# A change to a kernel

A Trainium2 kernel in raw Bass. Each change is traced through the code before it is run; then its result is given, and at the end why.

## The inputs

From the reference program:

~~~python
kernel_name = 'mk_conv_seq_d4_conv_nhwc256_r2_e030a0'
~~~

The reference program's inputs, by name, type and shape:

~~~text
x: float32 [4, 64, 128, 128]
L0_conv_w1: float32 [16, 64]
L0_conv_bn1_gamma: float32 [16]
L0_conv_bn1_beta: float32 [16]
L0_conv_bn1_mean: float32 [16]
L0_conv_bn1_var: float32 [16]
L0_conv_x_min: float32 [16, 4]
L0_conv_x_max: float32 [16, 4]
L0_conv_y_min: float32 [16, 4]
L0_conv_y_max: float32 [16, 4]
L0_conv_bn2_gamma: float32 [64]
L0_conv_bn2_beta: float32 [64]
L0_conv_bn2_mean: float32 [64]
L0_conv_bn2_var: float32 [64]
L1_conv_ln1_w: float32 [4, 64]
L1_conv_ln1_b: float32 [4, 64]
L1_conv_ln2_w: float32 [4, 64]
L1_conv_ln2_b: float32 [4, 64]
L1_conv_w1: float32 [4, 2, 64, 64]
L1_conv_w2: float32 [4, 2, 64, 64]
L1_conv_b1: float32 [4, 2, 64]
L1_conv_b2: float32 [4, 2, 64]
L1_conv_mlp_w1: float32 [4, 64, 256]
L1_conv_mlp_b1: float32 [4, 256]
L1_conv_mlp_w2: float32 [4, 256, 64]
L1_conv_mlp_b2: float32 [4, 64]
L2_conv_w1: float32 [16, 64]
L2_conv_bn1_gamma: float32 [16]
L2_conv_bn1_beta: float32 [16]
L2_conv_bn1_mean: float32 [16]
L2_conv_bn1_var: float32 [16]
L2_conv_x_min: float32 [16, 4]
L2_conv_x_max: float32 [16, 4]
L2_conv_y_min: float32 [16, 4]
L2_conv_y_max: float32 [16, 4]
L2_conv_bn2_gamma: float32 [64]
L2_conv_bn2_beta: float32 [64]
L2_conv_bn2_mean: float32 [64]
L2_conv_bn2_var: float32 [64]
L3_conv_w1: float32 [16, 64]
L3_conv_bn1_gamma: float32 [16]
L3_conv_bn1_beta: float32 [16]
L3_conv_bn1_mean: float32 [16]
L3_conv_bn1_var: float32 [16]
L3_conv_x_min: float32 [16, 4]
L3_conv_x_max: float32 [16, 4]
L3_conv_y_min: float32 [16, 4]
L3_conv_y_max: float32 [16, 4]
L3_conv_bn2_gamma: float32 [64]
L3_conv_bn2_beta: float32 [64]
L3_conv_bn2_mean: float32 [64]
L3_conv_bn2_var: float32 [64]
~~~

## The kernel

This version passes the check below. Parts that the changes do not touch are left out, as marked.

~~~python
from contextlib import ExitStack
import numpy as np
import concourse.bass as bass
from concourse import mybir
F32 = mybir.dt.float32
F16 = mybir.dt.float16
I32 = mybir.dt.int32
ALU = mybir.AluOpType
ACT = mybir.ActivationFunctionType
AX = mybir.AxisListType
P = 128
B, C = 4, 64
# ... lines 13 to 57 left out
def chain(eng, sem, count, ins):
    count[0] += 1
    ins.then_inc(sem, 1)
    eng.wait_ge(sem, count[0])
# ... lines 62 to 69 left out
def box_layer(nc, layer, const, w, turns, src, dst, zd, s_par, s_z_out):
    tag = f"box{layer}"
    par_before, z_before = layer * 16 * N_PAR, layer * 16 * UNITS // 4
    with ExitStack() as ctx:
        def sb(name, shape):
            return ctx.enter_context(nc.sbuf_tensor(f"{tag}_{name}", shape, F32))
# ... lines 76 to 105 left out
        s_step, s_sqrt, s_var = (sem(x) for x in ("step", "sqrt", "var"))
# ... lines 107 to 133 left out
        with nc.Block() as block:
# ... lines 135 to 178 left out
            def _(pool):
# ... lines 180 to 192 left out
                def make_raw(i, u):
                    if not is_first_group(i):
                        pool.wait_ge(s_taps, i * 3 + u - 2)
                    for axis in range(2):
                        e = edges[:, axis, :, bass.ds((i * 3 + u) * NB, NB)]
                        d = delta[:, axis, None, None, :].broadcast_to([P, 2, NB, P])
                        ins = nc.gpsimd.tensor_tensor(raw[:, u, 2 * axis:2 * axis + 2], d,
                                                      e[:, :, :, None].broadcast_to([P, 2, NB, P]), ALU.add)
# ... lines 201 to 216 left out
            def _(dve):
                n = [0]
                V = nc.vector
                def make_taps(i, u, part):
# ... lines 221 to 225 left out
                    elif part == 1:
# ... lines 227 to 234 left out
                V.tensor_scalar(inv1[:], bn1r[:, 1, :], BN1_EPS, None, ALU.add).then_inc(s_var1, 1)
                dve.wait_ge(s_sqrt1, 1)
                chain(dve, s_step, n, V.reciprocal(inv1[:], inv1[:]))
                chain(dve, s_step, n, V.tensor_tensor(inv1[:], inv1[:], bn1r[:, 0, :], ALU.mult))
# ... lines 239 to 242 left out
                V.tensor_scalar(inv1c[:], bn1c[:, 0:1], BN1_EPS, None, ALU.add).then_inc(s_var, 1)
                dve.wait_ge(s_sqrt, 1)
                chain(dve, s_step, n, V.reciprocal(inv1c[:], inv1c[:]))
                chain(dve, s_step, n, V.tensor_tensor(inv1c[:], inv1c[:], bn1c[:, 1:2], ALU.mult))
                chain(dve, s_step, n, V.tensor_tensor(bias1[:, 0:1], inv1c[:], bn1c[:, 2:3], ALU.mult))
                V.tensor_tensor(bias1[:, 1:2], bn1c[:, 3:4], bias1[:, 0:1], ALU.subtract).then_inc(s_bias1, 1)
                def second_bn():
                    dve.wait_ge(s_par, par_before + 16 * N_PAR)
                    V.tensor_scalar(t2[:, 0, :], bn2[:, 3, :], BN2_EPS, None, ALU.add).then_inc(s_var, 1)
                    dve.wait_ge(s_sqrt, 2)
                    chain(dve, s_step, n, V.reciprocal(t2[:, 0, :], t2[:, 0, :]))
                    chain(dve, s_step, n, V.tensor_tensor(t2[:, 0, :], t2[:, 0, :], bn2[:, 0, :], ALU.mult))
                    V.tensor_tensor(bias2, t2[:, 0, :], bn2[:, 2, :], ALU.mult)
                    V.tensor_tensor(t2[:, 1, :], edges[:, 0, 0, :], edges[:, 0, 1, :], ALU.subtract)
                    chain(dve, s_step, n, V.tensor_tensor(t2[:, 2, :], edges[:, 1, 0, :], edges[:, 1, 1, :],
                                                          ALU.subtract))
                    V.tensor_tensor(bias2, bn2[:, 1, :], bias2, ALU.subtract)
                    chain(dve, s_step, n, V.tensor_tensor(t2[:, 1, :], t2[:, 1, :], t2[:, 2, :], ALU.mult))
                    chain(dve, s_step, n, V.reciprocal(t2[:, 2, :], t2[:, 1, :]))
# ... lines 262 to 264 left out
                for t in range(0, UNITS, 2):
# ... lines 266 to 268 left out
                    V.tensor_scalar(zs[:, t % 4, :], banks[z_banks[t % 4]][:], bias1[:, 1:2], None, ALU.add
# ... lines 270 to 280 left out
                def group(i):
                    for l in range(steps(i)):
# ... lines 283 to 288 left out
                        V.tensor_tensor(summed[:, l % 2], pre[:, l % 2], res, ALU.add).then_inc(s_sum, 1)
# ... lines 290 to 294 left out
            def _(act):
# ... lines 296 to 334 left out
                def group(i):
                    for l in range(steps(i)):
# ... lines 337 to 344 left out
                        elif not is_first_group(i):
# ... lines 346 to 349 left out
            def _(pe):
# ... lines 351 to 359 left out
                def first(i, l):
# ... lines 361 to 363 left out
                    elif b == 0:
# ... lines 365 to 396 left out
        clear(nc, [s_par1, s_par_c, s_var1, s_sqrt1, s_w1, s_bias1, s_step, s_sqrt, s_var, s_z_mm, s_z_dve, s_z_act]
# ... lines 398 to 400 left out
def box_rows(nc, layer, const, w, src, dst, zd, s_par, s_z_out):
# ... lines 402 to 404 left out
    with ExitStack() as ctx:
        def sb(name, shape):
            return ctx.enter_context(nc.sbuf_tensor(f"{tag}_{name}", shape, F32))
# ... lines 408 to 435 left out
        s_step, s_sqrt, s_var = (sem(n) for n in ("step", "sqrt", "var"))
# ... lines 437 to 445 left out
        with nc.Block() as block:
# ... lines 447 to 473 left out
            def _(pool):
# ... lines 475 to 487 left out
                def make_raw(k):
                    if k >= 2:
                        pool.wait_ge(s_taps, k - 1)
                    for axis in range(2):
                        e = edges[:, axis, :, k * NB:(k + 1) * NB]
                        d = delta[:, axis, None, None, :].broadcast_to([P, 2, NB, P])
                        ins = nc.gpsimd.tensor_tensor(raw[:, k % 2, 2 * axis:2 * axis + 2], d,
                                                      e[:, :, :, None].broadcast_to([P, 2, NB, P]), ALU.add)
# ... lines 496 to 506 left out
            def _(dve):
# ... lines 508 to 522 left out
                V.tensor_scalar(inv1[:], bn1r[:, 1, :], BN1_EPS, None, ALU.add).then_inc(s_var1, 1)
                dve.wait_ge(s_sqrt1, 1)
                chain(dve, s_step, n, V.reciprocal(inv1[:], inv1[:]))
                chain(dve, s_step, n, V.tensor_tensor(inv1[:], inv1[:], bn1r[:, 0, :], ALU.mult))
# ... lines 527 to 530 left out
                V.tensor_scalar(inv1c[:], bn1c[:, 0:1], BN1_EPS, None, ALU.add).then_inc(s_var, 1)
                dve.wait_ge(s_sqrt, 1)
                chain(dve, s_step, n, V.reciprocal(inv1c[:], inv1c[:]))
                chain(dve, s_step, n, V.tensor_tensor(inv1c[:], inv1c[:], bn1c[:, 1:2], ALU.mult))
                chain(dve, s_step, n, V.tensor_tensor(bias1[:, 0:1], inv1c[:], bn1c[:, 2:3], ALU.mult))
                V.tensor_tensor(bias1[:, 1:2], bn1c[:, 3:4], bias1[:, 0:1], ALU.subtract).then_inc(s_bias1, 1)
                def second_bn():
                    dve.wait_ge(s_par, par_before + 16 * N_PAR)
                    V.tensor_scalar(t2[:, 0, :], bn2[:, 3, :], BN2_EPS, None, ALU.add).then_inc(s_var, 1)
                    dve.wait_ge(s_sqrt, 2)
                    chain(dve, s_step, n, V.reciprocal(t2[:, 0, :], t2[:, 0, :]))
                    chain(dve, s_step, n, V.tensor_tensor(t2[:, 0, :], t2[:, 0, :], bn2[:, 0, :], ALU.mult))
                    V.tensor_tensor(bias2, t2[:, 0, :], bn2[:, 2, :], ALU.mult)
                    V.tensor_tensor(t2[:, 1, :], edges[:, 0, 0, :], edges[:, 0, 1, :], ALU.subtract)
                    chain(dve, s_step, n, V.tensor_tensor(t2[:, 2, :], edges[:, 1, 0, :], edges[:, 1, 1, :],
                                                          ALU.subtract))
                    V.tensor_tensor(bias2, bn2[:, 1, :], bias2, ALU.subtract)
                    chain(dve, s_step, n, V.tensor_tensor(t2[:, 1, :], t2[:, 1, :], t2[:, 2, :], ALU.mult))
                    chain(dve, s_step, n, V.reciprocal(t2[:, 2, :], t2[:, 1, :]))
                    V.tensor_tensor(scale2, t2[:, 0, :], t2[:, 2, :], ALU.mult).then_inc(s_bn2, 1)
                def z_out(t):
# ... lines 552 to 554 left out
                    V.tensor_scalar(zs[:, t % 4], banks[z_banks[t % 2]][:], bias1[:, 1:2], None, ALU.add
# ... lines 556 to 574 left out
                for s in range(STEPS):
# ... lines 576 to 578 left out
                    V.tensor_tensor(summed[:, s % 2], pre[:, s % 2], res, ALU.add).then_inc(s_sum, 1)
# ... lines 580 to 677 left out
                    for j in range(NB):
                        mm = nc.tensor.matmul(banks[2 + s % 3][:, j * P:(j + 1) * P], taps[:, k % 3, 1, j, :],
                                              half1[:, s % 2, j, :], start=True, stop=True)
                    mm.then_inc(s_f2, 1)
                first(0)
                for s in range(STEPS):
                    if s + 1 < STEPS:
                        first(s + 1)
                    second(s)
        clear(nc, [s_par1, s_par_c, s_var1, s_sqrt1, s_w1, s_bias1, s_step, s_sqrt, s_var, s_turn, s_rows_dve, s_rows_act,
                   s_z_mm, s_z_dve, s_z_act] + s_image + s_z_ld
                  + [s_raw, s_clip, s_taps, s_bn2, s_f1, s_h1, s_f2, s_pre, s_sum, s_relu] + s_out)
        nc.all_engine_barrier()
GROUPS_K = (K + 2) // 3
GROUP_STEPS = 3 * B
N_PAR = 4 + 4 + 3
N_CHUNK = 17
GROUPS = C // 4
HB = 8
BLOCKS = P // HB
SH = 2 * HB
LOADS = 4
# ... lines 700 to 706 stand in the diff
ROOT_STEPS = 12
def image_of(n):
    return n // 8 * 2 + n % 2
def layer_of(n):
    return n // 2 % L
def fresh(n):
    return n < 0 or layer_of(n) == L - 1
# ... lines 714 to 722 stand in the diff
    if slot <= SPECTRUM_SLOT:
        return U_FORWARD + 4 * (slot - FORWARD_SLOT)
    if slot <= BACKWARD_SLOT:
        return min(U_SPECTRUM + slot - SPECTRUM_SLOT, U_BACKWARD)
    if slot <= NEXT_SLOTS[0]:
        return U_BACKWARD + 4 * (slot - BACKWARD_SLOT)
    return U_NEXT + sum(slot > s for s in NEXT_SLOTS)
def parts_in(q, s):
    return range(parts_before(4 * q + s), parts_before(4 * q + s + 1))
def chunk(i):
    return 1 if i == 0 else 4
def first_kw(i):
    return HALF if i == 0 else 4 * (i - 1)
def strip_row(k, u):
    return 112 - SH * k if u else SH * k
def block_row(q):
    return strip_row(q // 4, q // 2 % 2) + q % 2 * HB
def strip_pieces(k, u):
    if not u:
        return [(0, SH * k, SH)]
    return [(0, 113 - SH * k, SH)] if k else [(0, 113, SH - 1), (SH - 1, HALF, 1)]
def has_second(number):
    return 0 <= number < SETS * RUNS
def has_first(number):
    return 0 <= number < SETS * RUNS
FIRST_ROOT, END_ROOT = -7, SETS * RUNS - 1
def strips_of(r):
    if (r + 1) % SETS:
        order = ((1, 0, 3), (2, 0, 2), (1, 1, 1), (2, 1, 0))
    else:
        order = ((2, 0, 2), (1, 0, 1), (1, 1, 1), (2, 1, 0))
    return [(kind, u, lag) for kind, u, lag in order if (has_second(r + 1) if kind == 1 else has_first(r + 7))]
def strips_at(n, q):
# ... lines 756 to 761 stand in the diff
def root_step(nc, dve, step, n, view, j):
    V = nc.vector
    total, total_sq, v, r = (view(q) for q in range(4))
    if j:
        dve.wait_ge(step, n[0])
    if j == 0:
        ins = V.scalar_tensor_tensor(out=v, in0=total, scalar=-1.0 / (C * C), in1=total, op0=ALU.mult, op1=ALU.mult)
    elif j == 1:
        ins = V.scalar_tensor_tensor(out=v, in0=total_sq, scalar=1.0 / C, in1=v, op0=ALU.mult, op1=ALU.add)
    elif j == 2:
        ins = V.tensor_scalar(v, v, 0.0, LN_EPS, ALU.max, ALU.add)
    elif j == 3:
        ins = V.tensor_scalar(r.bitcast(I32), v.bitcast(I32), 1, None, ALU.logical_shift_right)
    elif j == 4:
        ins = V.tensor_scalar(r.bitcast(I32), r.bitcast(I32), -1.0, float(RSQRT_GUESS), ALU.mult, ALU.add)
    elif j in (5, 9):
        ins = V.tensor_tensor(total, r, r, ALU.mult)
    elif j == 6:
        ins = V.tensor_tensor(total, total, v, ALU.mult)
    elif j == 7:
        ins = V.scalar_tensor_tensor(out=total, in0=total, scalar=-10.0 / 3.0, in1=total, op0=ALU.add, op1=ALU.mult)
    elif j == 8:
        ins = V.scalar_tensor_tensor(out=r, in0=total, scalar=5.0, in1=r, op0=ALU.add, op1=ALU.mult)
    elif j == 10:
        ins = V.scalar_tensor_tensor(out=total, in0=total, scalar=-0.5 * CUBIC ** 3, in1=v, op0=ALU.mult, op1=ALU.mult)
    else:
        ins = V.scalar_tensor_tensor(out=r, in0=total, scalar=1.5 * CUBIC, in1=r, op0=ALU.add, op1=ALU.mult)
    n[0] += 1
    return ins.then_inc(step, 1)
def afno_layers(nc, const, w, src, dst):
    with ExitStack() as ctx:
        def sb(name, shape, dtype=F32):
            return ctx.enter_context(nc.sbuf_tensor(f"a_{name}", shape, dtype))
        def sem(name):
            s = ctx.enter_context(nc.semaphore(f"a_{name}"))
            sems.append(s)
            return s
        def psum(name, cols=BANK):
            return ctx.enter_context(nc.psum_tensor(f"a_{name}", [P, cols], F32))
        sems = []
        wide = psum("wide", 2 * BANK)
        turned, result = psum("turned"), psum("result")
        bank = [psum(f"bank{i}") for i in range(4)]
        x = sb("x", [P, P, C])
        y = [sb(f"y{i}", [P, C, P]) for i in range(2)]
        g = sb("g", [P, KW, 2, C])
        iy = g[:].rearrange("p k r c -> p (k r c)")[:, 0:C * P].rearrange("p (h c) -> p h c", c=C)
# ... lines 809 to 815 stand in the diff
        xf = sb("xf", [P, BANK])
        o1 = sb("o1", [P, BANK])
        o2 = sb("o2", [P, 3, 4, 2, C])
        mag = sb("mag", [P, 2, 4, 2, C])
        ends = sb("ends", [P, 2, 2, C])
        stat = sb("stat", [P, 4, SETS, 2, 2 * SH])
        ident, dft_w, dft_h, dft_hi, idft_e, idft_o, sym_e, sym_o = (
            sb(n, [P, P]) for n in ("ident", "dft_w", "dft_h", "dft_hi", "idft_e", "idft_o", "sym_e", "sym_o"))
        mix1_fold, mix2 = sb("mix1_fold", [P, L, P]), sb("mix2", [P, L, P])
        mix1_b, mix1_b0 = sb("mix1_b", [P, L]), sb("mix1_b0", [P, L])
        mix2_b = sb("mix2_b", [P, L, 2 * C])
        up_fold, up_b, up_b2 = sb("up_fold", [P, L, HID]), sb("up_b", [P, L, HC]), sb("up_b2", [P, L, HC])
        down, down_b = sb("down", [P, L, HC, C]), sb("down_b", [P, L])
        ln1, ln2 = sb("ln1", [P, L, 2]), sb("ln2", [P, L, 2])
        room = hidden[:].rearrange("p r j q -> p (r j q)")
        mix1, mix1_s = (room[:, i * L * P:(i + 1) * L * P].rearrange("p (l q) -> p l q", l=L) for i in range(2))
        up, up_s = (room[:, (2 + 2 * i) * L * P:(4 + 2 * i) * L * P].rearrange("p (l q) -> p l q", l=L) for i in range(2))
        centre = room[:, 6 * L * P:6 * L * P + P]
        s_const, s_wscaled, s_wfold, s_wready = (sem(n) for n in ("const", "wscaled", "wfold", "wready"))
        s_w = [sem(f"w{i}") for i in range(L)]
        s_raw = [sem(f"raw{i}") for i in range(2)]
        s_spill, s_reload = [sem(f"spill{i}") for i in range(8)], [sem(f"reload{i}") for i in range(8)]
        s_stage_out = [sem(f"stage_out{i}") for i in range(2)]
        s_stage = sem("stage")
        s_step, s_act_step = sem("step"), sem("act_step")
        s_sq, s_sq_read, s_root, s_y, s_fold = (sem(n) for n in ("sq", "sq_read", "root", "y", "fold"))
        s_zero, s_fw, s_g_dve, s_g_act = (sem(n) for n in ("zero", "fw", "g_dve", "g_act"))
        s_fh, s_xf, s_mix1, s_o1, s_mix2, s_o2 = (sem(n) for n in ("fh", "xf", "mix1", "o1", "mix2", "o2"))
        s_mag, s_top, s_masked, s_sym, s_ends = (sem(n) for n in ("mag", "top", "masked", "sym", "ends"))
        s_ih, s_iy = sem("ih"), [sem("iy_dve"), sem("iy_act")]
        s_iw, s_odd, s_even, s_x, s_x_up = (sem(n) for n in ("iw", "odd", "even", "x", "x_up"))
        s_y2, s_tr, s_yc, s_up, s_hid, s_down, s_delta, s_back, s_res = (
            sem(n) for n in ("y2", "tr", "yc", "up", "hid", "down", "delta", "back", "res"))
        def four(a):
# ... lines 850 to 855 stand in the diff
            i = fresh_count(n)
            return 16 * (SETS * i + k + 1 + (i + 1 if u else 0))
        def strip_of(n, k, u):
            row = strip_row(k, u)
            return stage[:, u] if fresh(n) else x[:, row:row + SH]
        def copy_spectrum(i, copy, negate, eng, step, count):
            ps, cs = four(bank[i % 4]), slice(4 * i, 4 * i + 4)
            re, im = ps[:, :, 0:KW].rearrange("p c k -> p k c"), ps[:, :, KW:P].rearrange("p c k -> p k c")
            copy(g[HALF:P, 1:KW - 1, 0, cs], im[HALF:P])
            chain(eng, step, count, negate(g[HALF:P, :, 1, cs], re[HALF:P]))
            copy(g[0:HALF + 1, :, 0, cs], re[0:HALF + 1])
            return copy(g[0:HALF + 1, 1:KW - 1, 1, cs], im[0:HALF + 1])
        def periods():
            for n in range(-2, RUNS + 1):
                for q in range(BLOCKS if n < RUNS else 2):
                    yield n, q
        def parts(n, q, s, inverse, forward, spectrum, backward):
            for u in parts_in(q, s):
                if u < U_FORWARD:
                    if 0 <= n < RUNS:
                        inverse(n, INVERSES // 2 + u)
                elif 0 <= n + 1 < RUNS:
                    if u < U_SPECTRUM:
                        forward(n + 1, u - U_FORWARD)
                    elif u < U_BACKWARD:
                        spectrum(n + 1, u - U_SPECTRUM)
                    elif u < U_NEXT:
                        backward(n + 1, u - U_BACKWARD)
                    else:
                        inverse(n + 1, u - U_NEXT)
        with nc.Block() as block:
            @block.sync
            def _(sp):
# ... lines 889 to 894 left out
                def spill(n, k, u):
                    row = strip_row(k, u)
                    sp.wait_ge(s_res, BLOCKS * n + 4 * k + 2 * u + 2)
# ... lines 898 to 900 left out
                def store_stage(n, k, u):
                    sp.wait_ge(s_stage, 2 * (SETS * fresh_count(n) + k) + u + 1)
                    for a, h, m in strip_pieces(k, u):
                        sp.dma_start(dst[image_of(n + 2)][:, h:h + m], stage[:, u, a:a + m]).then_inc(s_stage_out[u], 16)
                def reload(n, k, u):
                    row = strip_row(k, u)
                    if n >= 1:
                        sp.wait_ge(s_spill[2 * k + u], spilled(k, u, n - 1))
                        if not fresh(n - 1) and has_first(SETS * (n + 1) + k):
                            sp.wait_ge(s_y, 2 * (SETS * (n + 1) + k) + u + 1)
# ... lines 911 to 920 left out
                for n, q in periods():
                    if q == 0 and n >= 0 and n + 2 < RUNS and fresh(n):
                        load_raw(n)
                    if q % 4 == 3 and 0 <= n < RUNS:
                        spill(n, q // 4, 0)
                    if q % 4 == 3 and n + 2 < RUNS and fresh(n):
                        store_stage(n, q // 4, 0)
                    if q % 4 == 3:
                        m, k = (n, q // 4 - 1) if q >= 4 else (n - 1, SETS - 1)
                        if 0 <= m + 1 < RUNS:
                            for u in range(2):
                                reload(m + 1, k, u)
                    if q % 4 == 0:
                        m, k = (n, q // 4 - 1) if q else (n - 1, SETS - 1)
                        if -2 <= m and m + 2 < RUNS and fresh(m):
                            store_stage(m, k, 1)
                    if q % 4 == 1:
                        m, k = (n, q // 4 - 1) if q > 1 else (n - 1, SETS - 1)
                        if 0 <= m < RUNS:
                            spill(m, k, 1)
                for k in range(SETS):
                    for u in range(2):
                        sp.wait_ge(s_spill[2 * k + u], spilled(k, u, RUNS - 1))
            @block.gpsimd
            def _(pool):
                G = nc.gpsimd
                def inverse(n, j):
# ... lines 948 to 950 left out
                    if j == 0:
                        G.tensor_tensor(x[:, P - 1:P], x[:, P - 1:P], odd[:, HB - 1:HB], ALU.add)
                    G.tensor_tensor(x[:, lo:lo + m], x[:, lo:lo + m], odd[:, 0:m], ALU.subtract).then_inc(s_x_up, 1)
                def other(n, i):
                    pass
                def normalise(i):
                    if i % 4 == 0:
                        pool.wait_ge(s_root, i // 4 - 1 - FIRST_ROOT + 1)
                    if i >= 2:
                        pool.wait_ge(s_tr, i - 1)
                    row, r = block_row(i % BLOCKS), (i // 4 - 1) % SETS
                    r = stat[:, 3, r, 0, i % 4 * HB:(i % 4 + 1) * HB]
                    G.tensor_tensor(rows(y2[:, i % 2]), x[:, row:row + HB], r[:, :, None].broadcast_to([P, HB, C]),
                                    ALU.mult).then_inc(s_y2, 1)
                def next_y(n, k, u):
                    number = SETS * (n + 2) + k
                    pool.wait_ge(s_root, number - 7 - FIRST_ROOT + 1)
# ... lines 968 to 971 left out
                    std = stat[:, 3, (number - 7) % SETS, 1, u * SH:(u + 1) * SH][:, None, :]
                    to = upper[:] if u else y[n % 2][:, :, SH * k:SH * k + SH]
                    G.tensor_tensor(to, strip_of(n, k, u).rearrange("p h c -> p c h"), std.broadcast_to([P, C, SH]),
                                    ALU.mult).then_inc(s_y, 1)
                def fold(n, k, half):
                    number, m = SETS * (n + 2) + k, SH if k else SH - 1
                    yn, here = y[n % 2], slice(113 - SH * k, 113 - SH * k + m)
                    mirrored = slice(P - here.start, P - here.stop, -1)
                    if half == 0:
                        pool.wait_ge(s_y, 2 * number + 2)
                        if k == 0:
                            G.tensor_copy(yn[:, :, HALF:HALF + 1], upper[:, :, SH - 1:SH])
                        G.tensor_tensor(yn[:, :, here], yn[:, :, mirrored], upper[:, :, 0:m], ALU.subtract)
                    else:
                        G.tensor_tensor(yn[:, :, mirrored], yn[:, :, mirrored], upper[:, :, 0:m], ALU.add
                                        ).then_inc(s_fold, 1)
                def spectrum(n, t):
                    for j in ((t - 3,) if t < N_CHUNK + 1 else (t - 3, t - 2)):
                        if 0 <= j < N_CHUNK:
                            masked(n, j)
                def masked(n, j):
                    before, mask = N_CHUNK * n, mag[:, j % 2, :, 0]
# ... lines 994 to 1002 left out
                    ins.then_inc(s_masked, 1)
                for n, q in periods():
                    Q = BLOCKS * n + q
                    m, k = (n, q // 4 - 1) if q >= 4 else (n - 1, SETS - 1)
                    comes = -2 <= m and m + 2 < RUNS
                    for s in range(4):
                        parts(n, q, s, inverse, other, spectrum, other)
                        if s == 0 and 0 <= Q + 2 < BLOCKS * RUNS:
                            normalise(Q + 2)
# ... lines 1012 to 1018 left out
            def _(dve):
                count = [0]
# ... lines 1021 to 1028 left out
                for l in range(L):
# ... lines 1030 to 1032 left out
                    V.scalar_tensor_tensor(out=mix1_b0[:, l:l + 1], in0=bank[l][:, P + HID:P + HID + 1], scalar=float(P),
                                           in1=mix1_b[:, l:l + 1], op0=ALU.mult, op1=ALU.add)
                    V.tensor_tensor(up_b2[:, l], bank[l][:, P + HID + 1:P + HID + 1 + HC], up_b[:, l], ALU.add
                                    ).then_inc(s_wready, 1)
                def inverse(n, j):
# ... lines 1038 to 1043 left out
                    V.tensor_tensor(x[:, here], ev, x[:, here], ALU.add)
                    V.tensor_tensor(x[:, lo:lo + m], ev[:, ::-1][:, 0:m], x[:, lo:lo + m], ALU.add).then_inc(s_even, 1)
# ... lines 1046 to 1048 left out
                    V.tensor_tensor(x[:, row], od[:, 0:m][:, ::-1], x[:, row], ALU.add).then_inc(s_x, 1)
                def forward(n, i):
                    if i % 2 == 0:
# ... lines 1052 to 1058 left out
                        copy_spectrum(i, V.tensor_copy, lambda o, a: V.tensor_scalar(o, a, -1.0, None, ALU.mult),
                                      dve, s_step, count).then_inc(s_g_dve, 1)
                def spectrum(n, t):
                    m1, before = y[n % 2], N_CHUNK * n
# ... lines 1063 to 1067 left out
                    if 0 <= j < N_CHUNK:
                        k = chunk(j)
                        dve.wait_ge(s_mix2, before + j + 1)
                        if j >= 3:
                            dve.wait_ge(s_masked, before + j - 2)
                        V.tensor_tensor(o2[:, j % 3, 0:k].rearrange("p k r c -> p k (r c)"), four(bank[3])[:, 0:k],
                                        mix2_b[:, layer_of(n), None, :].broadcast_to([P, k, P]), ALU.add
# ... lines 1075 to 1079 left out
                    for j in ((t - 3,) if t < N_CHUNK + 1 else (t - 3, t - 2)):
                        if 0 <= j < N_CHUNK:
                            masks(n, j)
                def masks(n, j):
                    before = N_CHUNK * n
                    k, top = chunk(j), mag[:, j % 2, :, 0]
                    dve.wait_ge(s_mag, before + j + 1)
                    V.tensor_tensor(top[:, 0:k], top[:, 0:k], mag[:, j % 2, 0:k, 1], ALU.max).then_inc(s_top, 1)
# ... lines 1088 to 1090 left out
                    if i % 2 == 0:
                        dve.wait_ge(s_ih, GROUPS * n + i + 1)
                        V.tensor_copy(iy[:, :, 4 * i:4 * i + 4], four(bank[i % 4]).rearrange("p c h -> p h c")
                                      ).then_inc(s_iy[0], 1)
                def residual(i):
                    row = block_row(i % BLOCKS)
                    dve.wait_ge(s_back, i + 1)
                    V.tensor_tensor(x[:, row:row + HB], rows(turned), x[:, row:row + HB], ALU.add).then_inc(s_res, 1)
                def sum_up(r, kind, u):
                    if kind == 1:
                        n, k = divmod(r + 1, SETS)
                        dve.wait_ge((s_x, s_x_up)[u], INVERSES * n + 2 * k + 2)
                        row = strip_row(k, u)
                        strip = x[:, row:row + SH]
                    else:
                        n, k = divmod(r + 7, SETS)
                        n -= 2
                        if fresh(n):
                            dve.wait_ge(s_stage, 2 * (SETS * fresh_count(n) + k) + u + 1)
                        else:
                            dve.wait_ge(s_res, BLOCKS * n + 4 * k + 2 * u + 2)
                        strip = strip_of(n, k, u)
# ... lines 1113 to 1131 stand in the diff
                    if 0 <= Q - 2 < BLOCKS * RUNS:
# ... lines 1133 to 1143 stand in the diff
                count = [0]
                with nc.allow_non_contiguous_dma("small weights"):
                    act.dma_start(centre, const[CENTRE]).then_inc(s_const, 16)
                    for l in range(L):
                        loads = []
                        for t, n in ((mix1, "w1"), (mix2, "w2")):
                            for i in range(2):
                                for j in range(2):
                                    loads.append((t[i * C:(i + 1) * C, l, j * C:(j + 1) * C], w[n][l, (i + j) % 2]))
                        for t, n in ((ln1, "ln1"), (ln2, "ln2")):
                            for i in range(2):
                                loads.append((t[i * C:(i + 1) * C, l, 0:1], w[n + "_w"][l].rearrange("(c a) -> c a", a=1)))
                            loads.append((t[0:C, l, 1:2], w[n + "_b"][l].rearrange("(c a) -> c a", a=1)))
                        loads.append((mix1_b[:, l:l + 1], w["b1"][l].rearrange("r (c a) -> (r c) a", a=1)))
                        loads.append((mix2_b[:, l], w["b2"][l].rearrange("r c -> (r c)").partition_broadcast(P)))
                        for i in range(2):
                            loads.append((up[i * C:(i + 1) * C, l], w["mlp_w1"][l]))
                        loads.append((up_b[:, l], w["mlp_b1"][l].rearrange("(j p) -> p j", p=P)))
                        loads.append((down[:, l], w["mlp_w2"][l].rearrange("(j p) c -> p j c", p=P)))
                        for i in range(2):
                            loads.append((down_b[i * C:(i + 1) * C, l:l + 1], w["mlp_b2"][l].rearrange("(c a) -> c a", a=1)))
                        assert len(loads) == N_WLOAD
                        for o, i in loads:
                            act.dma_start(o, i).then_inc(s_w[l], 16)
                def inverse(n, j):
                    act.wait_ge(s_iw, INVERSES * n + j + 1)
                    act.wait_ge(s_x_up, INVERSES * n + j)
                    A(odd[:].rearrange("p h c -> p (h c)"), bank[2 * (j % 2) + 1][:], ACT.Copy).then_inc(s_odd, 1)
                def forward(n, i):
                    if i % 2 == 1:
# ... lines 1174 to 1176 left out
                        copy_spectrum(i, lambda o, a: A(o, a, ACT.Copy), lambda o, a: A(o, a, ACT.Copy, scale=-1.0),
                                      act, s_act_step, count).then_inc(s_g_act, 1)
                def spectrum(n, t):
                    before, l = N_CHUNK * n, layer_of(n)
                    j = t - 1
                    if 0 <= j < N_CHUNK:
                        cols = chunk(j) * P
                        if j == 0:
                            act.wait_ge(s_wready, l + 1)
                        act.wait_ge(s_mix1, before + j + 1)
                        if j >= 1:
                            act.wait_ge(s_mix2, before + j)
                        first = 0
                        if j == 1:
                            A(o1[:, 0:1], bank[2][:, 0:1], ACT.Relu, bias=mix1_b0[:, l:l + 1])
                            first = 1
                        A(o1[:, first:cols], bank[2][:, first:cols], ACT.Relu, bias=mix1_b[:, l:l + 1]
                          ).then_inc(s_o1, 1)
                    if t < N_CHUNK:
                        cols = chunk(t) * P
                        act.wait_ge(s_fh, before + t + 1)
                        if t >= 1:
                            act.wait_ge(s_mix1, before + t)
                        A(xf[:, 0:cols], bank[0][:, 0:cols], ACT.Copy).then_inc(s_xf, 1)
                def magnitude(n, t):
                    before, j = N_CHUNK * n, t - 2
# ... lines 1203 to 1208 stand in the diff
                def other(n, i):
                    pass
                def backward(n, i):
                    if i % 2 == 1:
                        act.wait_ge(s_ih, GROUPS * n + i + 1)
                        A(iy[:, :, 4 * i:4 * i + 4], four(bank[i % 4]).rearrange("p c h -> p h c"), ACT.Copy
                          ).then_inc(s_iy[1], 1)
                def gelu(i, j):
                    l = layer_of(i // BLOCKS)
                    act.wait_ge(s_up, HC * i + j + 1)
                    if j == 0 and i >= 2:
                        act.wait_ge(s_down, i - 1)
                    A(hidden[:, i % 2, j], wide[:], ACT.Gelu, bias=up_b2[:, l, j:j + 1]).then_inc(s_hid, 1)
                def operand(i):
                    act.wait_ge(s_tr, i + 1)
                    if i >= 2:
                        act.wait_ge(s_up, HC * (i - 1))
                    A(yc[:, i % 2], turned[:], ACT.Copy).then_inc(s_yc, 1)
                def mlp_delta(i):
                    l = layer_of(i // BLOCKS)
                    act.wait_ge(s_down, i + 1)
                    if i >= 1:
                        act.wait_ge(s_back, i)
                    A(delta[:], result[:], ACT.Identity, bias=down_b[:, l:l + 1]).then_inc(s_delta, 1)
                def square(r, kind, u):
                    if kind == 1:
                        n, k = divmod(r + 1, SETS)
                        act.wait_ge((s_x, s_x_up)[u], INVERSES * n + 2 * k + 2)
                        row = strip_row(k, u)
                        strip = x[:, row:row + SH]
                    else:
                        n, k = divmod(r + 7, SETS)
                        n -= 2
                        if fresh(n):
                            act.wait_ge(s_stage, 2 * (SETS * fresh_count(n) + k) + u + 1)
                        else:
# ... lines 1245 to 1253 stand in the diff
                        act.wait_ge(s_raw[n % 2], 16 * LOADS * (fresh_count(n) // 2 + 1))
                    if number:
                        act.wait_ge(s_y, 2 * number - 2 + u + 1)
                    if fresh_count(n) or k:
                        act.wait_ge(s_stage_out[u], staged(k - 1, u, n) if k else 16 * (SETS + u) * fresh_count(n))
                    for a, h, m in strip_pieces(k, u):
                        ins = A(stage[:, u, a:a + m], y[n % 2][:, :, h:h + m].rearrange("p c h -> p h c"), ACT.Copy)
                    ins.then_inc(s_stage, 1)
                for n, q in periods():
                    Q = BLOCKS * n + q
                    mlp = 0 <= Q < BLOCKS * RUNS
                    if 0 <= Q + 1 < BLOCKS * RUNS:
                        operand(Q + 1)
                    if mlp:
                        gelu(Q, 0)
                    if q % 4 == 3 and n + 2 < RUNS and fresh(n):
# ... lines 1270 to 1287 stand in the diff
                            fill_stage(m, k, 1)
            @block.tensor
            def _(pe):
                M = nc.tensor.matmul
                pe.wait_ge(s_const, 16 * 9)
                for l in range(L):
                    pe.wait_ge(s_wscaled, 2 * l + 2)
                    M(bank[l][:, 0:P], centre, mix1_s[:, l], start=True, stop=True)
                    M(bank[l][:, P:P + HID], centre, up_s[:, l], start=True, stop=True)
                    M(bank[l][:, P + HID:P + HID + 1], mix1[0:C, l], ln1[0:C, l, 1:2], start=True, stop=True)
                    for j in range(HC):
                        mm = M(bank[l][:, P + HID + 1 + j:P + HID + 2 + j], up[0:C, l, j * P:(j + 1) * P], ln2[0:C, l, 1:2],
                               start=True, stop=True)
                    mm.then_inc(s_wfold, 1)
                def inverse(n, j):
                    if j == 0:
                        pe.wait_ge(s_iy[0], GROUPS // 2 * (n + 1))
                        pe.wait_ge(s_iy[1], GROUPS // 2 * (n + 1))
                    elif j >= 2:
                        pe.wait_ge(s_x, INVERSES * n + j - 1)
                    ev, od = bank[2 * (j % 2)], bank[2 * (j % 2) + 1]
                    low = P - HB - HB * j + 1
                    M(ev[:], idft_e[:], iy[:, HB * j:HB * j + HB], start=True, stop=True)
# ... lines 1311 to 1314 left out
                def forward(n, i):
                    if i == 0:
                        pe.wait_ge(s_fold, SETS * (n + 1))
# ... lines 1318 to 1328 left out
                def spectrum(n, t):
                    before, l = N_CHUNK * n, layer_of(n)
                    j = t - 2
                    if 0 <= j < N_CHUNK:
# ... lines 1333 to 1340 left out
                    if 0 <= j < N_CHUNK:
# ... lines 1342 to 1346 left out
                    if t < N_CHUNK:
# ... lines 1348 to 1357 left out
                    if t == 8:
                        pe.wait_ge(s_masked, before + 2)
                        M(bank[1][:, 0:2 * C], sym_e[:], ends[:, :, 0, :], start=True, stop=False)
                        M(bank[1][:, 0:2 * C], sym_o[:], ends[:, :, 1, :], start=False, stop=True).then_inc(s_sym, 1)
                def backward(n, i):
                    if i == 0:
                        pe.wait_ge(s_masked, N_CHUNK * (n + 1))
# ... lines 1365 to 1370 left out
                def mlp_up(i, j):
                    l = layer_of(i // BLOCKS)
# ... lines 1373 to 1380 left out
                def mlp_down(i, j):
                    l = layer_of(i // BLOCKS)
                    pe.wait_ge(s_hid, HC * i + j + 1)
                    if i:
                        pe.wait_ge(s_delta, i)
                    for half in range(2):
                        mm = M(result[half * C:(half + 1) * C, :], down[:, l, j, :],
                               hidden[:, i % 2, j, half * BANK:(half + 1) * BANK], start=j == 0, stop=j == HC - 1)
                    if j == HC - 1:
                        mm.then_inc(s_down, 1)
                def turn(i):
                    pe.wait_ge(s_y2, i + 1)
                    if i:
                        pe.wait_ge(s_yc, i)
                    if i >= 4:
                        pe.wait_ge(s_res, i - 3)
                    for h in range(HB // 2):
                        mm = nc.tensor.transpose(turned[:, h * P:(h + 1) * P], y2[:, i % 2, h * P:(h + 1) * P], ident[:])
                    mm.then_inc(s_tr, 1)
                def turn_back(i):
                    pe.wait_ge(s_delta, i + 1)
                    pe.wait_ge(s_yc, min(i + 4, BLOCKS * RUNS))
                    if i + 4 > BLOCKS * RUNS:
                        pe.wait_ge(s_res, i)
                    for k in range(HB // 2):
                        mm = nc.tensor.transpose(turned[:, k * P:(k + 1) * P], delta[:, k * P:(k + 1) * P], ident[:])
                    mm.then_inc(s_back, 1)
                for n, q in periods():
                    Q = BLOCKS * n + q
                    mlp = 0 <= Q < BLOCKS * RUNS
                    if mlp:
                        mlp_up(Q, 0)
# ... lines 1413 to 1425 stand in the diff
                    parts(n, q, 3, inverse, forward, spectrum, backward)
        clear(nc, sems)
        nc.all_engine_barrier()
LAYER_INPUTS = {
    "L0_conv": ["w1", "bn1_gamma", "bn1_beta", "bn1_mean", "bn1_var", "x_min", "x_max", "y_min", "y_max",
                "bn2_gamma", "bn2_beta", "bn2_mean", "bn2_var"],
    "L1_conv": ["ln1_w", "ln1_b", "ln2_w", "ln2_b", "w1", "w2", "b1", "b2", "mlp_w1", "mlp_b1", "mlp_w2", "mlp_b2"],
}
LAYER_INPUTS["L2_conv"] = LAYER_INPUTS["L3_conv"] = LAYER_INPUTS["L0_conv"]
def build(nc, ins, out):
    const = ins["constants"]
    part = {t: {n: ins[f"{t}_{n}"] for n in names} for t, names in LAYER_INPUTS.items()}
    def scratch(name, shape):
        return nc.dram_tensor(name, shape, F32, kind="Internal").ap()
    turned = [scratch(f"turned{i}", [B, P, C, P]) for i in range(3)]
    rows = scratch("rows", [B, P, P, C])
    z = [scratch(f"z{i}", [B, K, P, P]) for i in range(3)]
    x = ins["x"]
    def edges(w, p, q):
        return w | {"p_max": w[p + "_max"], "p_min": w[p + "_min"], "q_max": w[q + "_max"], "q_min": w[q + "_min"]}
    def from_turned(t):
        return {"pcq": lambda b: t[b], "half": lambda b, h: t[b, h * HALF:(h + 1) * HALF].rearrange("w c h -> c w h")}
# ... lines 1448 to 1457 left out
def kernel(**inputs):
# ... lines 1459 to 1464 left out
    aps = {n: nc.dram_tensor(f"in_{n}", a.shape, mybir.dt.from_np(a.dtype), kind="ExternalInput").ap()
           for n, a in arrays.items()}
    out = nc.dram_tensor("out", (B, C, P, P), F32, kind="ExternalOutput").ap()
# ... lines 1468 to 1470 left out
~~~

## The check

Each version is built for the chip and then run in the instruction-level simulator with its race detector on. The run must end, and the outputs must be finite and agree with the reference within bounds. A version can fail by a data race, a semaphore race, a deadlock, NaN or inf, wrong values, a read of memory that it has not written, or a refusal by the build. The simulator fills memory that was never written with NaN and refuses most reads of bytes that still belong to an earlier tile. The race detector takes semaphore waits and drains, with what follows from them, as order. Queue order serves between TensorE's matmuls and transposes, except in the row-tile case below; on another engine it does not order a compute instruction's write after an earlier compute instruction's read, whatever the distance. It also counts as data races, when nothing orders them, two engines on one PSUM bank and 32-partition quadrant, reads included; two matmuls from different row tiles of one tiling mode into one bank and quadrant; and two Pool instructions in which different Q7 cores both read or both write the same 16 partitions, the cores being counted from each operand's start partition. A wait on an engine's compute instruction covers its earlier compute instructions. Most reads of SBUF or PSUM bytes last written under another tensor's name are refused, padding included.

## Change 1, to the kernel above

~~~diff
--- before.py
+++ after.py
@@ -700,7 +700,6 @@
 INVERSES = HALF // HB
 SETS = 4
 RUNS = B * L
-SQ = 1
 N_WLOAD = 22
 RSQRT_GUESS = 0x5F3759DF
 CUBIC = 3.0 / 8.0
@@ -714,9 +713,9 @@
 def fresh_count(n):
     return sum(fresh(m) for m in range(-2, n) if m + 2 < RUNS)
 U_INVERSE, U_FORWARD, U_SPECTRUM, U_BACKWARD, U_NEXT, U_END = 0, 4, 20, 39, 55, 59
-REST_SLOTS = (3, 9, 17, 18)
+REST_SLOTS = (3, 7, 17, 18)
 FORWARD_SLOT, SPECTRUM_SLOT, BACKWARD_SLOT = 19, 23, 44
-NEXT_SLOTS = (48, 49, 53, 57)
+NEXT_SLOTS = (48, 49, 51, 53)
 def parts_before(slot):
     if slot <= FORWARD_SLOT:
         return sum(slot > s for s in REST_SLOTS)
@@ -756,6 +755,8 @@
     r = SETS * n + (q + 2) // 4
     lag = (1 - q) % 4
     return [(r, kind, u) for kind, u, at in strips_of(r) if at == lag] if FIRST_ROOT <= r < END_ROOT else []
+def in_mag(r, kind, u):
+    return (r + 1) % SETS == 0 and (kind, u) == (1, 1)
 def squares_before(r, kind=None, u=None):
     n = sum(len(strips_of(m)) for m in range(FIRST_ROOT, r))
     return n if kind is None else n + [(k, v) for k, v, _ in strips_of(r)].index((kind, u))
@@ -809,7 +810,7 @@
         hidden = sb("hidden", [P, 2, HC, 2 * BANK])
         delta = sb("delta", [P, BANK])
         y2, yc = sb("y2", [P, 2, BANK]), sb("yc", [P, 2, BANK])
-        sq = sb("sq", [P, SQ, SH, C])
+        sq = sb("sq", [P, SH, C])
         odd = sb("odd", [P, HB, C])
         upper = sb("upper", [P, C, SH])
         stage = sb("stage", [P, 2, SH, C])
@@ -850,6 +851,8 @@
             return a.rearrange("p (a b) -> p a b", a=4)
         def rows(a):
             return a.rearrange("p (h c) -> p h c", c=C)
+        def squares_of(r, kind, u):
+            return mag[:].rearrange("p t k r c -> p (t k r) c") if in_mag(r, kind, u) else sq[:]
         def spilled(k, u, n):
             return 16 * (n + 1) * len(strip_pieces(k, u))
         def staged(k, u, n):
@@ -1113,19 +1116,21 @@
                     i = squares_before(r, kind, u)
                     V.tensor_reduce(stat[:, 0, r % SETS, kind - 1, u * SH:(u + 1) * SH], strip, AX.X, ALU.add)
                     dve.wait_ge(s_sq, i + 1)
-                    V.tensor_reduce(stat[:, 1, r % SETS, kind - 1, u * SH:(u + 1) * SH], sq[:, i % SQ], AX.X, ALU.add
+                    V.tensor_reduce(stat[:, 1, r % SETS, kind - 1, u * SH:(u + 1) * SH], squares_of(r, kind, u), AX.X, ALU.add
                                     ).then_inc(s_sq_read, 1)
-                def root(r):
+                def root(r, js):
                     lo, hi = 0 if has_second(r + 1) else 1, 2 if has_first(r + 7) else 1
-                    dve.wait_ge(s_sq_read, squares_before(r + 1))
-                    if has_second(r - 3):
-                        dve.wait_ge(s_y2, 4 * (r - 3) + 4)
-                    if has_first(r + 3):
-                        dve.wait_ge(s_y, 2 * (r + 3) + 2)
-                    for j in range(ROOT_STEPS):
+                    if js[0] == 0:
+                        dve.wait_ge(s_sq_read, squares_before(r + 1))
+                        if has_second(r - 3):
+                            dve.wait_ge(s_y2, 4 * (r - 3) + 4)
+                        if has_first(r + 3):
+                            dve.wait_ge(s_y, 2 * (r + 3) + 2)
+                    for j in js:
                         root_step(nc, dve, s_step, count, lambda p: stat[:, p, r % SETS, lo:hi, :], j)
-                    dve.wait_ge(s_step, count[0])
-                    dve.sem_inc(s_root, 1)
+                        if j == ROOT_STEPS - 1:
+                            dve.wait_ge(s_step, count[0])
+                            dve.sem_inc(s_root, 1)
                 for n, q in periods():
                     Q, r = BLOCKS * n + q, SETS * n + q // 4
                     parts(n, q, 0, inverse, forward, spectrum, backward)
@@ -1133,11 +1138,16 @@
                         residual(Q - 2)
                     for s in range(1, 4):
                         parts(n, q, s, inverse, forward, spectrum, backward)
-                        if s == (3 if q == 5 else 1):
+                        if s == (3 if q in (5, 12) else 1):
                             for strip in strips_at(n, q):
                                 sum_up(*strip)
-                            if q % 4 == 1 and FIRST_ROOT <= r < END_ROOT:
-                                root(r)
+                        if FIRST_ROOT <= r < END_ROOT:
+                            if q in (1, 13) and s == 1:
+                                root(r, range(ROOT_STEPS))
+                            if (q, s) in ((5, 3), (9, 2)):
+                                root(r, range(ROOT_STEPS // 2))
+                            if (q, s) in ((6, 1), (9, 3)):
+                                root(r, range(ROOT_STEPS // 2, ROOT_STEPS))
             @block.scalar
             def _(act):
                 A = nc.scalar.activation
@@ -1203,6 +1213,8 @@
                     if 0 <= j < N_CHUNK:
                         k = chunk(j)
                         act.wait_ge(s_o2, before + j + 1)
+                        if j == 0 and n:
+                            act.wait_ge(s_sq_read, squares_before(SETS * (n - 1) - 1, 1, 1) + 1)
                         if j >= 2:
                             act.wait_ge(s_masked, before + j - 1)
                         A(mag[:, j % 2, 0:k], o2[:, j % 3, 0:k], ACT.Abs).then_inc(s_mag, 1)
@@ -1245,9 +1257,11 @@
                             act.wait_ge(s_res, BLOCKS * n + 4 * k + 2 * u + 2)
                         strip = strip_of(n, k, u)
                     i = squares_before(r, kind, u)
-                    if i >= SQ:
-                        act.wait_ge(s_sq_read, i - SQ + 1)
-                    A(sq[:, i % SQ], strip, ACT.Square).then_inc(s_sq, 1)
+                    if in_mag(r, kind, u):
+                        act.wait_ge(s_masked, N_CHUNK * (n + 1))
+                    elif i:
+                        act.wait_ge(s_sq_read, i)
+                    A(squares_of(r, kind, u), strip, ACT.Square).then_inc(s_sq, 1)
                 def fill_stage(n, k, u):
                     number = SETS * (n + 2) + k
                     if k == 0:
@@ -1270,18 +1284,25 @@
                         fill_stage(n, q // 4, 0)
                     parts(n, q, 0, inverse, forward, spectrum, backward)
                     parts(n, q, 0, other, other, magnitude, other)
+                    if q != 12:
+                        for strip in strips_at(n, q):
+                            square(*strip)
                     parts(n, q, 1, inverse, forward, spectrum, backward)
-                    for strip in strips_at(n, q):
-                        square(*strip)
+                    if q == BACKWARD_SLOT // 4 - 1:
+                        parts(n, q, 1, other, other, magnitude, other)
                     if mlp:
                         gelu(Q, 1)
-                    parts(n, q, 1, other, other, magnitude, other)
+                    if q != BACKWARD_SLOT // 4 - 1:
+                        parts(n, q, 1, other, other, magnitude, other)
                     parts(n, q, 2, inverse, forward, spectrum, backward)
                     if 0 <= Q - 1 < BLOCKS * RUNS:
                         mlp_delta(Q - 1)
                     parts(n, q, 2, other, other, magnitude, other)
                     parts(n, q, 3, inverse, forward, spectrum, backward)
                     parts(n, q, 3, other, other, magnitude, other)
+                    if q == 12:
+                        for strip in strips_at(n, q):
+                            square(*strip)
                     if q % 4 == 0:
                         m, k = (n, q // 4 - 1) if q else (n - 1, SETS - 1)
                         if -2 <= m and m + 2 < RUNS and fresh(m):
@@ -1413,13 +1434,15 @@
                     parts(n, q, 0, inverse, forward, spectrum, backward)
                     if 0 <= Q - 2 < BLOCKS * RUNS:
                         turn_back(Q - 2)
-                    if 0 <= Q - 1 < BLOCKS * RUNS:
+                    if 0 <= Q - 1 < BLOCKS * RUNS and not 4 <= q < 12:
                         mlp_down(Q - 1, 0)
                     parts(n, q, 1, inverse, forward, spectrum, backward)
                     if mlp:
                         mlp_up(Q, 1)
                     parts(n, q, 2, inverse, forward, spectrum, backward)
                     if 0 <= Q - 1 < BLOCKS * RUNS:
+                        if 4 <= q < 12:
+                            mlp_down(Q - 1, 0)
                         mlp_down(Q - 1, 1)
                     if 0 <= Q + 2 < BLOCKS * RUNS:
                         turn(Q + 2)
~~~

### Trace

1. Hunks in order.
   - `SQ` is removed and `sq` becomes `[P, SH, C]`.
   - `REST_SLOTS` and `NEXT_SLOTS` move inverse j=5 to slot 7, j=2 to slot 51 and j=3 to slot 53.
   - `in_mag` and `squares_of` send one strip per run to `mag`.
   - `sum_up` reads `squares_of`.
   - `root` takes `js` and is split at q=5/6 and within q=9. The q=12 sums move to s=3.
   - `magnitude` gains a wait on `s_sq_read`. `square` waits on `s_masked` or `s_sq_read`.
   - ACT squares move after part 0, or to the end for q=12. At q=10 the magnitude goes before `gelu(Q, 1)`.
   - PE delays `mlp_down(Q-1, 0)` for q=4..11, affecting bank `result`.

2. Shapes. `mag` is `[P, 2, 4, 2, C]`, and merging t, k and r gives 16 rows of 64. With HB=8, SH is 16, so the view matches `strip` `[P, 16, C]`. ACT writes it and DVE reads it, both in SBUF. Square writes all 16 rows before the reduce, so no element is unwritten. SBUF does not grow.

3. Which strip uses `mag`? `(r + 1) % SETS == 0` means r=4n+3, which `strips_at` gives for q=10..13. The order is (2,0) at lag 2 (q=11), (1,0) and (1,1) at lag 1 (q=12), (2,1) at lag 0 (q=13). So only (1,1) at q=12 goes to `mag`. The first is r=-1, in period -1.

4. Is `mag` free when Square writes it? Inside `square`, `n, k = divmod(r + 1, SETS)` makes n the next run n', with k=0. The wait is `N_CHUNK * (n + 1)` = 17(n'+1). Spectrum of n' runs in period n'-1 at slots 23..41, t=0..18, and `masked` covers j=0..16 by slot 41 (q=10). PE `backward(n')` waits for the same count. The middle of `masked` is left out, but each `s_masked` increment follows the pool's use of that chunk. The square's slot, the end of q=12, is later, so the wait is reachable.

5. Is the next Abs ordered after the reduce? `magnitude(n, t)` at j=0 waits for `squares_before(SETS * (n - 1) - 1, 1, 1) + 1`. For n=1 that names r=-1, for n=2 r=3: the previous run's `mag` square in each case. j=0 precedes j=1 on ACT, so both halves are covered. DVE's `max` into `mag` follows `s_mag`. For n=0 no square came before. The wait names exactly the right strip.

6. Does `sq` stay protected? A non-mag strip i waits `s_sq_read >= i`, so all earlier reads are done. At q=12, (1,0) waits for its predecessor; (1,1) writes `mag` only; (2,1) at q=13 waits for both. `s_sq` may run two ahead, but DVE waits `i + 1` with `>=`, and increments come in strip order. That closes both the overwrite and the count.

7. Do the moved inverses leave the squared rows alone? `strip_pieces` puts image row 113 at x row 112 and row 64 at x row 127, so x rows of the upper half are shifted by one. With `low = P - HB - HB * j + 1`, j=2 (image 105..112) falls on x rows 104..111, and on 16..23 below. The q=12 squares read rows 0..15 and 112..127, which j=0 and j=1 finish; the waits `INVERSES * n + 2` cover those. The printed `lo` definition is left out; the shift follows from `strip_pieces`. No overlap.

8. Are the inverse results there for the kind-1 squares now placed after part 0? At q=2, r=4n+1, k=2: `s_x >= 8n+6` needs j=5, now slot 7 (q=1). At q=6: 8n+8 needs slots 17 and 18. At q=14: 8n'+4 needs j=3, slot 53 (q=13). At q=12, j=0,1 are in slots 48,49 and the square comes after slot 51. All supplied earlier.

9. Can an early kind-2 square block its own supplier? At q=4k+3 the strip needs `residual(Q-2)` in the same q. DVE runs that after part 0. It needs `turn_back(Q-2)`, whose `s_yc` count Q+2 comes from `operand(Q + 1)` at the start of ACT's q, and whose delta is from ACT's previous q. PE's part 0 needs ACT part 0 and earlier, which precedes the square. At q=4k+5 the same holds. For `fresh` runs, `fill_stage(.., 0)` precedes at q=4k+3 and `fill_stage(.., 1)` at q=4k+4. No cycle.

10. Reloads for earlier inverses. j=2 needs strip k=1, reloaded by SP at q=11 after `next_y(n, 1, u)`, which needs root 4n+2, finished at (9,3). SP at q=11 waits on `s_res` 16n+10, that is DVE `residual(9)` at q=11. All precede slot 51. j=5 shares strip k=2 with j=4 at slot 3, reloaded at q=15 of the previous period. The DVE reload wait lies in omitted lines.

11. Split root. (5,3) and (6,1) both give r=4n+1; (9,2) and (9,3) give 4n+2. j=6 waits `step` at the current count, and anything chained in between counts in the same list, so the wait still covers j=5. At q=6 s=1, `sum_up` writes stat slot (4n+2)%4, not the open one. `s_root` is raised once, after j=11, behind a wait. At q=5, 9 and 13 the final sum precedes the root.

12. Does the later root stall the pool into a cycle? `normalise(16n+8)` at pool q=6 s=0 waits for root 4n+1, finished at DVE (6,1). DVE up to there needs `residual(4)`, hence `turn(7)` and `normalise(7)`, already issued by the pool at q=5. DVE spectrum at slots 23..25 has t≤2 and reaches no `s_masked` wait, since that needs j≥3. The square of q=6 needs inverses 6 and 7 from q=4. PE meets `turn(Q+2)` only at the end of q=6. It closes.

13. ACT at q=10: magnitude j=16 before `gelu(10, 1)` waits `s_o2`, from DVE slot 41 and PE part 1, which precedes `mlp_up(Q, 1)`. Pool's masks up to j=14 come at slot 40, before its `normalise`. No dependence on that gelu.

14. PE delay: `mlp_down(Q-1, 0)` now sits just before `(Q-1, 1)`, with the same `start`/`stop` and the same bank. Its `s_delta` wait is already covered by `turn_back(Q-2)`. `gelu(Q, 0)` needs only `s_down` Q-1, from the previous q. Accumulation is unchanged. No wait for `mlp_up` is lost: the moved wait, `HC * i + 1`, was weaker than the wide-bank reuse requires.

15. Forecast: no fault found. The riskiest new access is Square into `mag`, closed by `act.wait_ge(s_masked, N_CHUNK * (n + 1))` before it and the `s_sq_read` wait in `magnitude` after it. The remaining risk is in omitted pool and inverse lines. The version is expected to pass.

Verdict before the run: it passes the check (chance of passing: 86 in 100).

### Result

The version passed the check. It also gave the right result on a Trainium2 chip.

## Why change 1 passed

A near version deadlocked:

~~~text
DeadlockException: Deadlock detected!
simulate(): machine quiescent with 12 timeline(s) still parked — deadlock:
  Core 0: ACT waits for DVE, DVE waits for ACT.
  The program has branches, so an instruction said to be still to come may never run.
  Core 0: ACT is stuck at I-13230 (Activation, kernel.py:1220): a_sq_read (Sem181) is 25 and must be >= 31. DVE I-5922 (TensorReduce, kernel.py:1119) would add 1, but comes 15 instructions after I-5894, where DVE is stuck; 230 more instructions would add to it.
[cut]
~~~

From that version to this one:

~~~diff
--- before.py
+++ after.py
@@ -1215,5 +1215,5 @@
                         act.wait_ge(s_o2, before + j + 1)
                         if j == 0 and n:
-                            act.wait_ge(s_sq_read, squares_before(SETS * n - 1, 1, 1) + 1)
+                            act.wait_ge(s_sq_read, squares_before(SETS * (n - 1) - 1, 1, 1) + 1)
                         if j >= 2:
                             act.wait_ge(s_masked, before + j - 1)
@@ -1259,5 +1259,5 @@
                     i = squares_before(r, kind, u)
                     if in_mag(r, kind, u):
-                        act.wait_ge(s_masked, N_CHUNK * n)
+                        act.wait_ge(s_masked, N_CHUNK * (n + 1))
                     elif i:
                         act.wait_ge(s_sq_read, i)
~~~

The riskiest step is lending `mag` to one squared strip per run, between the last use of `mag` in one spectrum pass and its first rewrite in the next. Before the square, `act.wait_ge(s_masked, N_CHUNK * (n + 1))` covers all 17 chunks. Before the next pass's first Abs, `magnitude` waits for the reduction of the previous borrowed strip.

The rule comes from the code. ACT runs `magnitude(n, 2)` in period n-1 at q=6. The borrowed strip of run n, r = 4n-1, is squared by ACT in that same period at the end of q=12. A wait for that strip's reduction therefore stands ahead of the Square that feeds it.

The near version had exactly that wait. For n=1, `squares_before(SETS * n - 1, 1, 1) + 1` counts 12 strips for r=-7..-2, 4 for r=-1, 12 for r=0..2, then 2 + 1, which is 31. The message shows ACT held at 31 with `a_sq_read` at 25. DVE in turn waits for ACT, likely in `masks` on `s_mag`.

The passing `squares_before(SETS * (n - 1) - 1, 1, 1) + 1` names r=-1 and needs 12 + 2 + 1 = 15, already reached at 25. It still covers the last read of `mag`, made one period earlier.

The trace in hindsight. The forecast was right. Step 5 decided it: it names r=-1 for n=1 and r=3 for n=2, the previous borrowed strips, and the near version's demand for 31 shows what the later strip would do. Step 5 did not write out the count of 15.

Steps 4, 7, 10 and 14 rest partly on left-out lines: the middle of `masked`, the definition of `lo`, the DVE reload wait and the waits in `mlp_up`. For the simulated run, the pass settles those doubts about order. The separate chip run gave the right result.

To carry over. When a scratch buffer is lent between passes of a software pipeline, compute which period issues the instruction that a reuse wait names, and check that whatever feeds it from the waiting engine stands earlier on that engine's own queue.
